# A change to a kernel

A Trainium2 kernel in raw Bass. Each change is traced through the code before it is run; then its result is given, and at the end why.

## The inputs

From the reference program:

~~~python
kernel_name = 'mk_vit_tower_cls_d2_tok_img256_r4_427aee'
~~~

The reference program's inputs, by name, type and shape:

~~~text
x: float32 [4, 3, 64, 64]
cls_tok: float32 [1, 1, 64]
L0_tok_ln1_g: float32 [192]
L0_tok_ln1_b: float32 [192]
L0_tok_W1: float32 [192, 64]
L0_tok_b1: float32 [64]
L0_tok_ln2_g: float32 [64]
L0_tok_ln2_b: float32 [64]
L0_tok_Wp1: float32 [64, 64]
L0_tok_bp1: float32 [64]
L0_tok_lnp_g: float32 [64]
L0_tok_lnp_b: float32 [64]
L0_tok_Wp2: float32 [64, 64]
L0_tok_bp2: float32 [64]
L0_attn_log_lambda_real: float32 [64]
L0_attn_lambda_imag: float32 [64]
L0_attn_log_dt: float32 [64]
L0_attn_B: float32 [64, 64]
L0_attn_C_real: float32 [64, 64]
L0_attn_C_imag: float32 [64, 64]
L0_ffn_Wq_pk: float32 [64, 512]
L0_ffn_pk_keys: float32 [2, 64, 8, 32]
L0_ffn_Wq: float32 [64, 512]
L0_ffn_keys_table: float32 [32768, 64]
L0_ffn_values_table: float32 [32768, 64]
L0_ffn_Wo: float32 [512, 64]
L1_attn_W1: float32 [64, 64]
L1_attn_W2: float32 [64, 64]
L1_attn_bias: float32 [64]
L1_attn_memory_weights: float32 [41, 64]
L1_ffn_Wr: float32 [64, 8]
L1_ffn_br: float32 [8]
L1_ffn_W1: float32 [8, 64, 64]
L1_ffn_b1: float32 [8, 64]
L1_ffn_g1: float32 [8, 64]
L1_ffn_be1: float32 [8, 64]
L1_ffn_m1: float32 [8, 64]
L1_ffn_v1: float32 [8, 64]
L1_ffn_W2: float32 [8, 64, 64]
L1_ffn_b2: float32 [8, 64]
L1_ffn_g2: float32 [8, 64]
L1_ffn_be2: float32 [8, 64]
L1_ffn_m2: float32 [8, 64]
L1_ffn_v2: float32 [8, 64]
L1_ffn_Wo: float32 [8, 64, 64]
L1_ffn_bo: float32 [8, 64]
~~~

## The kernel

This version passes the check below. Parts that the changes do not touch are left out, as marked.

~~~python
from collections import namedtuple
from contextlib import ExitStack
import concourse.bass as bass
from concourse import mybir
ALU = mybir.AluOpType
ACT = mybir.ActivationFunctionType
AX = mybir.AxisListType.X
F32 = mybir.dt.float32
BF16 = mybir.dt.bfloat16
NB = 4
D = 64
SEG = 64
REP = 3
T = 1 + REP * SEG
TOK = NB * SEG
FLAT = NB * (T - 1) + 1
CLS = FLAT - 1
TIMED = NB * T
HALF_F = [(0, 2 * (T - 1)), (2 * (T - 1), FLAT)]
HALF_T = [(0, 2 * T), (2 * T, TIMED)]
PATCH = 192
PC = PATCH // 2
EPS = 1e-5
TOP_LINKS = 13
BN_EPS = 1e-3
H = 8
NK = 64
TOPK = 16
DK = 32
GUARD = 60.0
SLACK = float(2 ** -22)
NEG = -3.0e38
STAIR = [TOPK // (a + 1) for a in range(TOPK)]
NCAND = sum(STAIR)
WIDE = FLAT + FLAT % 2
WH = WIDE // 2
TILE = 128
NTILE = (FLAT - 1) // TILE
JH = 32
CH = 16
GRP = 4
NTG = 2 * CH // GRP
ND, NE, NW = 4, 2, 4
HALF_CH = CH
Q_AT, QK_AT, VW_AT, PT_AT, Y_AT = 0, 2, 6, 10, 12
QS_AT, EXP_AT, VS_AT, PTS_AT = 2, 7, 9, 12
MASK_AT, REC_AT, RES_AT = 4, 8, 14
TAPS = 40
PAIRS = (TAPS + 2) // 2
E_ = 8
EP = E_ // 2
C64 = dict(tok_b1=0, ln2_g=1, ln2_b=2, bp1=3, lnp_g=4, lnp_b=5, bp2=6, cls=7, l1_bias=8, m0=9,
           Wp1=10, Wp2=74, BT2=138, W1=266, W2=330, Wr=394, end=402)
C128 = dict(lr=0, li=1, ldt=2, CriT=3, CirT=67, end=131)
CC = dict(ident=0, m0=TILE, m1=2 * TILE, end=2 * TILE + T)
MOE_P = 10
SEMS = """
in_x in_tokp in_p64 in_p128 in_const in_sel in_keys in_wqo in_moe in_moe_w in_fir
ones_ready pool_chain dve_chain top_chain
tok_mean tok_xc tok_sq tok_var tok_std tok_xn tok_z tok_zb tok_h tok_hb silu_e silu_out tok_o tok_ready cls_ready
ssm_exp ssm_n2 ssm_rn ssm_r2 ssm_r ssm_r0 ssm_rinv ssm_ri2 ssm_phase ssm_wc ssm_bx ssm_g ssm_q ssm_q2 ssm_y res_flat
pk_m pk_mc identb_ready sel_ready xst_ready sim_done sims_ready cut_e cut_es s0p_ready zinv_ready
s1h s1r s1m s1p_ready s0q_ready settled tr0_done tr0_read trz_done trz_read tr1_done tr1_read even_ready
b_ready d_ready e_ready w_ready w_used acc_read
tab0 tab1 tab2 tab3 tab4 tab5 tab6 tab7
timed_ready wst_ready kvh_ready q_done q_ready qk_done sc_ready nm_ready p_exp rec_ready p_ready pt_done pt_ready
vw_done vw_ready pv_done res_att
fir_w fir_pad fir_in fir_tot fir_tb fir_tbs fir_done res_fir
bn_sd bn_rec bn_ready
moe_feat moe_log moe_nm moe_le moe_gate moe_gt moe_gts moe_gb moe_gbs moe_h1 moe_a1 moe_h2 moe_a2 moe_w2g moe_y out_ready
out_done
""".split()
Semaphores = namedtuple("Semaphores", SEMS)
LN_SEMS = ("mean", "xc", "sq", "var", "std", "out")
LnSemaphores = namedtuple("LnSemaphores", LN_SEMS)
def tower(nc, xT, tokp, p64, p128, const, sel, pkw, table, wqo, fir, moe, moe_w, out):
    with ExitStack() as ctx:
        def sb(name, shape, dt=F32):
            return ctx.enter_context(nc.sbuf_tensor(name, shape, dt))
        ps = ctx.enter_context(nc.psum_tensor("ps", [128, 8, 512], F32))
        s = Semaphores(*[ctx.enter_context(nc.semaphore(n)) for n in SEMS])
        LN_BASE = dict(ln2=0, lnp=1, lns=2, lnf=3, lna=5, lnm=7)
        ln = LnSemaphores(*[ctx.enter_context(nc.semaphore("ln_" + n)) for n in LN_SEMS])
        kv = sb("kv", [128, H, WIDE])
        zbc = sb("zbc", [128, H, WIDE])
        rings = sb("rings", [128, (ND + NE + NW) * WIDE])
        taken = {}
        def part(region, shape, dt=F32, stage=0):
            flat = region.rearrange("p a b -> p (a b)") if region.ndim == 3 else region
            flat = flat if region.dtype == F32 else flat.bitcast(F32)
            n = 1
            for x in shape[1:]:
                n *= x
            words = n if dt == F32 else n // 2
            at = taken.get((region.name, stage), 0)
            taken[region.name, stage] = at + words
            assert at + words <= flat.shape[1]
            v = flat[0:shape[0], at:at + words]
            v = v if dt == F32 else v.bitcast(dt)
            names = "abcde"[:len(shape) - 1]
            if len(names) > 1:
                v = v.rearrange(f"p ({' '.join(names)}) -> p {' '.join(names)}",
                                **dict(zip(names[1:], shape[2:])))
            return v
        x_sb = part(zbc[:], [PC, 2, TOK])
        tokp_sb = sb("tokp_sb", [PC, 4 + 2 * D])
        p64_sb = sb("p64_sb", [D, C64["end"]])
        p128_sb = sb("p128_sb", [128, C128["end"]])
        const_sb = sb("const_sb", [128, CC["end"]])
        sel_sb = sb("sel_sb", [3 * JH, CH, 128], BF16)
        pkw_sb = part(zbc[:], [128, 2, 4, 64])
        fir_sb = sb("fir_sb", [128, PAIRS + 1 + 2 * D])
# ... lines 113 to 118 left out
        def col(name, n=1):
            return p64_sb[:, C64[name]:C64[name] + n]
        def par(name, n=1):
            return p128_sb[:, C128[name]:C128[name] + n]
        ident = const_sb[:, CC["ident"]:CC["ident"] + 128]
        mask0 = const_sb[:, CC["m0"]:CC["m0"] + TILE]
# ... lines 125 to 136 left out
        g_sb = part(kv[:], [128, NB, T])
        res = sb("res", [D, FLAT])
        x1 = part(zbc[:], [D, TOK + 1])
        x2 = sb("x2", [D, FLAT])
        m_sb = sb("m_sb", [D, 2 * H * NK])
        identb = sb("identb", [128, 128], BF16)
        xst = sb("xst", [D, 2, TILE])
        sim = part(rings[:], [128, 2, 2 * H, NK])
        rest_sims = part(kv[:], [128, 2 * H, NK], stage=1)
        top = part(rings[:], [128, 2 * H, TOPK])
        cand = part(kv[:], [128, 2, H, NCAND], stage=1)
        best = sb("best", [128, H, TOPK])
        cut = sb("cut", [128, 3, H])
        ez = sb("ez", [128, 2, H, TOPK])
        zinv = sb("zinv", [128, 2, H])
        s0p = part(rings[:], [128, 2, H, 2, NK])
        s1p = part(rings[:], [128, 2, 2 * H, 3, JH], BF16)
        s1r = part(rings[:], [128, 2 * H, JH])
        s0t = sb("s0t", [128, H, WIDE])
        s1t_all = sb("s1t", [128, 2 * H, WIDE], BF16)
        s1t = s1t_all[0:3 * JH]
        tab_sb = sb("tab_sb", [128, NTG, GRP, 128])
        ring = rings[:].rearrange("p (a n) -> p a n", n=WIDE)
        d_sb, e_sb, w_sb = ring[:, 0:ND], ring[:, ND:ND + NE], ring[:, ND + NE:ND + NE + NW]
        tab_in = [s.tab0, s.tab1, s.tab2, s.tab3, s.tab4, s.tab5, s.tab6, s.tab7]
        x2t = sb("x2t", [D, TIMED])
        rest = sb("rest", [D, TIMED])
        wqo_sb = sb("wqo_sb", [128, H, D])
        wst = sb("wst", [128, D])
        kvh = sb("kvh", [128, NB, T])
        q_sb = sb("q_sb", [D, NB, T])
        a0 = sb("a0", [TILE, NB, TILE])
        a1 = sb("a1", [T - TILE, NB, T])
        amax = sb("amax", [TILE, 2, NB])
        asum = sb("asum", [TILE, 2, NB])
        arec = sb("arec", [TILE, 2, NB])
        pt0 = sb("pt0", [TILE, NB, TILE])
        pt1 = sb("pt1", [TILE, NB, T - TILE])
        pt2 = sb("pt2", [T - TILE, NB, T - TILE])
        vw0 = sb("vw0", [TILE, NB, D])
        vw1 = sb("vw1", [T - TILE, NB, D])
        def settle(eng):
            eng.sem_inc(s.settled, 1)
        sel_in = part(rings[:], [3 * JH, CH, 128], stage=1)
        moew = part(s0t[:], [128, 5, E_ * D])
        xpad = part(s0t[:], [128, NB, TAPS + T])
        firw = part(s0t[:], [128, PAIRS, D])
        firm = part(s0t[:], [128, PAIRS])
        xl = part(s1t_all[:], [D, TIMED])
        h1 = part(s1t_all[:], [128, 2, NB, T])
        h2 = part(s1t_all[:], [128, 2, NB, T])
        gb = part(s1t_all[:], [128, EP, T])
        tot = sb("tot", [D, 3, NB])
        feat = sb("feat", [D, T])
        lg = sb("lg", [TILE, 3, 2, E_])
        lsum = sb("lsum", [TILE, 3, 2])
        gt = sb("gt", [E_, T])
        w1m, w2m, wom = moew[0:D, 0], moew[:, 1].rearrange("p (a k) -> p a k", a=EP), moew[:, 2].rearrange("p (a k) -> p a k", a=EP)
        bom, brm, e8m = moew[0:E_, 3, 0:D], moew[0:1, 3, D:D + E_], moew[0:E_, 4].rearrange("p (a k) -> p a k", a=EP)
        pe = act = dve = None
        nlink = [0]
        def link(ins):
            nlink[0] += 1
            ins.then_inc(s.dve_chain, 1)
            dve.wait_ge(s.dve_chain, nlink[0])
        def ln_pe(k, src, ready, need, parts, banks):
            for i, (a, b) in enumerate(parts):
                pe.wait_ge(ready, need[i])
                nc.tensor.matmul(ps[0:D, banks[0] + i, 0:b - a], ones64[:], src[:, a:b],
                                 start=True, stop=True).then_inc(ln.mean, 1)
            for i, (a, b) in enumerate(parts):
                pe.wait_ge(ln.sq, LN_BASE[k] + i + 1)
                nc.tensor.matmul(ps[0:D, banks[1] + i, 0:b - a], ones64[:], lnw[:, 1, a:b],
                                 start=True, stop=True).then_inc(ln.var, 1)
        def ln_act(k, parts, banks):
            for i, (a, b) in enumerate(parts):
                act.wait_ge(ln.xc, LN_BASE[k] + i + 1)
                nc.scalar.activation(lnw[:, 1, a:b], lnw[:, 0, a:b], ACT.Square).then_inc(ln.sq, 1)
            for i, (a, b) in enumerate(parts):
                act.wait_ge(ln.var, LN_BASE[k] + i + 1)
                nc.scalar.activation(lnw[:, 2, a:b], ps[0:D, banks[1] + i, 0:b - a], ACT.Sqrt,
                                     bias=eps_sb[0:D, 0:1]).then_inc(ln.std, 1)
        def ln_dve(k, src, dst, parts, banks, affine=None):
            for i, (a, b) in enumerate(parts):
                dve.wait_ge(ln.mean, LN_BASE[k] + i + 1)
                nc.vector.tensor_tensor(lnw[:, 0, a:b], src[:, a:b], ps[0:D, banks[0] + i, 0:b - a],
                                        ALU.subtract).then_inc(ln.xc, 1)
            for i, (a, b) in enumerate(parts):
# ... lines 225 to 227 left out
                if affine:
                    link(last)
                    last = nc.vector.tensor_scalar(dst[:, a:b], dst[:, a:b], affine[0], affine[1],
                                                   ALU.mult, ALU.add)
                last.then_inc(ln.out, 1)
        block = ctx.enter_context(nc.Block())
        @block.sync
        def _(sp):
# ... lines 236 to 244 left out
            with sp.Fori(0, H - 1) as h:
                for g in range(NTG):
                    sp.wait_ge(s.w_used, NW + h * 2 * CH + (g + 1) * GRP)
                    sp.dma_start(tab_sb[:, g], table[bass.ds((h + 1) * NTG + g, 1)]
                                 .rearrange("o p c k -> (o p) c k")).then_inc(tab_in[g], 16)
            sp.wait_ge(s.w_used, NW + H * 2 * CH)
            sp.dma_start(moew, moe_w).then_inc(s.in_moe_w, 16)
            for a, (lo, hi) in enumerate(HALF_T):
# ... lines 253 to 256 left out
        def _(pool):
            n = [0]
            def pl(ins):
                n[0] += 1
                ins.then_inc(s.pool_chain, 1)
                pool.wait_ge(s.pool_chain, n[0])
            nc.gpsimd.memset(onesp[:], 1.0 / PATCH)
            nc.gpsimd.memset(ones64[:], 1.0 / D)
# ... lines 265 to 268 left out
            def c(k):
                return sp_[:, k:k + 1]
            tt, ts, stt = nc.gpsimd.tensor_tensor, nc.gpsimd.tensor_scalar, nc.gpsimd.scalar_tensor_tensor
            pool.wait_ge(s.in_p128, 16)
            pool.wait_ge(s.ssm_exp, 2)
            pl(ts(c(DT), c(DT), 0.005, 0.1, ALU.max, ALU.min))
            pl(tt(c(AR), c(DT), c(EL), ALU.mult))
# ... lines 276 to 281 left out
            pl(tt(c(N2), c(OM), c(OM), ALU.mult))
            tt(c(N2), c(N2), c(AI2), ALU.add).then_inc(s.ssm_n2, 1)
            pl(tt(c(T1), c(AR2), c(AI2), ALU.add))
            pl(ts(c(T1), c(T1), -1.0, 1.0, ALU.mult, ALU.add))
            pl(tt(c(BRE), c(DT), c(OM), ALU.mult))
            pl(tt(c(BIM), c(DT), c(AI), ALU.mult))
            pool.wait_ge(s.ssm_rn, 1)
            pl(tt(c(ARE), c(T1), c(RN), ALU.mult))
            pl(tt(c(AIM), c(AI), c(RN), ALU.mult))
# ... lines 291 to 294 left out
            pl(tt(c(T1), c(AIM), c(AIM), ALU.mult))
            tt(c(R2), c(R2), c(T1), ALU.add).then_inc(s.ssm_r2, 1)
            pool.wait_ge(s.ssm_rinv, 1)
            pl(tt(c(T1), c(R2), c(RI), ALU.mult))
            pl(tt(c(R), c(R), c(T1), ALU.add))
            ts(c(R), c(R), 0.5, None, ALU.mult).then_inc(s.ssm_r, 1)
            pool.wait_ge(s.ssm_ri2, 1)
            pl(nc.gpsimd.memset(ph[:, 0, 0:1], 1.0))
            pl(nc.gpsimd.memset(ph[:, 1, 0:1], 0.0))
# ... lines 304 to 306 left out
            while m < T - 1:
                w = min(m, T - 1 - m)
                cm, sm = ph[:, 0, m:m + 1], ph[:, 1, m:m + 1]
                cs, ss = ph[:, 0, 1:1 + w], ph[:, 1, 1:1 + w]
                ts(pht[:, 0, 0:w], ss, sm, None, ALU.mult)
                pl(ts(pht[:, 1, 0:w], ss, cm, None, ALU.mult))
                ts(ph[:, 0, m + 1:m + 1 + w], cs, cm, None, ALU.mult)
                pl(ts(ph[:, 1, m + 1:m + 1 + w], cs, sm, None, ALU.mult))
                tt(ph[:, 0, m + 1:m + 1 + w], ph[:, 0, m + 1:m + 1 + w], pht[:, 0, 0:w], ALU.subtract)
                pl(tt(ph[:, 1, m + 1:m + 1 + w], ph[:, 1, m + 1:m + 1 + w], pht[:, 1, 0:w], ALU.add))
                m += w
            for lo, a, b, neg in ((0, BRE, BIM, False), (D, BIM, BRE, True)):
                q = slice(lo, lo + D)
                pl(ts(pin[q, :], ph[q, 0, :], sp_[q, a:a + 1], None, ALU.mult))
                pl(ts(pin2[q, :], ph[q, 1, :], sp_[q, b:b + 1], None, ALU.mult))
                last = tt(pin[q, :], pin[q, :], pin2[q, :], ALU.subtract if neg else ALU.add)
                pl(last) if lo == 0 else last.then_inc(s.ssm_phase, 1)
            pool.wait_ge(s.ssm_phase, 1)
            pl(ts(wcs[0:D, 0, :], p128_sb[0:D, C128["CriT"]:C128["CriT"] + D], 1.0, None, ALU.mult))
            pl(ts(wcs[D:128, 0, :], p128_sb[D:128, C128["CriT"]:C128["CriT"] + D], -1.0, None, ALU.mult))
            ts(wcs[:, 1, :], par("CirT", D), -1.0, None, ALU.mult).then_inc(s.ssm_wc, 1)
            pool.wait_ge(s.ssm_g, NB)
            nc.gpsimd.memset(vq[:, 1, CLS:CLS + 1], 0.0)
            tt(vq[:, 1, 0:CLS].rearrange("p (b t) -> p b t", b=NB), g_sb[:, :, 1:T],
               ph[:, 1, 1:T].unsqueeze(1).broadcast_to([128, NB, T - 1]), ALU.mult).then_inc(s.ssm_q2, 1)
            nc.gpsimd.memset(s0t[:, :, FLAT:WIDE], -1.0)
            nc.gpsimd.memset(s1t[:, :, FLAT:WIDE], 0.0).then_inc(s.even_ready, 1)
            def pieces(u, n, rows):
                pool.wait_ge(s.s1h, n + 1)
                pool.wait_ge(s.s1p_ready, n + 1)
                tt(s1r[0:rows], sim[0:rows, u, H:2 * H].rearrange("p h (j k) -> p (h j) k", j=2),
                   s1p[0:rows, u, :, 0], ALU.subtract).then_inc(s.s1r, 1)
                pool.wait_ge(s.s1m, n + 1)
                tt(s1p[0:rows, u, :, 2], s1r[0:rows], s1p[0:rows, u, :, 1], ALU.subtract).then_inc(s.s1p_ready, 1)
                pool.wait_ge(s.s0p_ready, n + 1)
                tt(s0p[0:rows, u, :, 1], sim[0:rows, u, 0:H], cut[0:rows, 2].unsqueeze(2).broadcast_to([rows, H, NK]),
                   ALU.subtract).then_inc(s.s0q_ready, 1)
            pool.sem_inc(s.s1p_ready, 1)
            with pool.Fori(0, NTILE // 2) as i:
                for u in range(2):
                    pieces(u, 2 * i + u, TILE)
            pieces(0, NTILE, 1)
            with pool.Fori(0, H) as h:
                pool.wait_ge(s.acc_read, h + 2)
                pool.wait_ge(s.vw_done, 2 * h + 1)
                kh, zh = kv[:, bass.ds(h, 1), :], zbc[:, bass.ds(h, 1), :]
                tt(kvh[:, :, 1:T], kh[:, :, 0:CLS].rearrange("p o (b t) -> p (o b) t", b=NB),
                   zh[:, :, 0:CLS].rearrange("p o (b t) -> p (o b) t", b=NB), ALU.mult)
                tt(kvh[:, :, 0:1], kh[:, :, CLS:FLAT].broadcast_to([128, NB, 1]),
                   zh[:, :, CLS:FLAT].broadcast_to([128, NB, 1]), ALU.mult).then_inc(s.kvh_ready, 1)
                for a in range(2):
                    b2 = slice(2 * a, 2 * a + 2)
                    pool.wait_ge(s.rec_ready, 2 * h + a + 1)
                    tt(a0[:, b2], a0[:, b2], arec[:, 0, b2].unsqueeze(2).broadcast_to([TILE, 2, TILE]), ALU.mult)
                    tt(a1[:, b2], a1[:, b2], arec[0:T - TILE, 1, b2].unsqueeze(2).broadcast_to([T - TILE, 2, T]),
                       ALU.mult).then_inc(s.p_ready, 1)
            pool.wait_ge(s.bn_rec, 1)
            prm = moe_sb[:].rearrange("p a (l k) -> p a l k", l=2)
            pl(tt(bn[:, 0], prm[:, :, :, 1], bn[:, 0], ALU.mult))
            pl(tt(bn[:, 2], prm[:, :, :, 0], prm[:, :, :, 3], ALU.subtract))
            pl(tt(bn[:, 2], bn[:, 2], bn[:, 0], ALU.mult))
            tt(bn[:, 1], bn[:, 2], prm[:, :, :, 2], ALU.add).then_inc(s.bn_ready, 1)
            pool.wait_ge(s.in_fir, 16)
            pool.wait_ge(s.w_used, NW + H * 2 * CH)
            nc.gpsimd.memset(xpad[:, :, 0:TAPS + 1], 0.0)
            pl(ts(firm, fir_sb[:, 0:PAIRS], fir_sb[:, PAIRS:PAIRS + 1], None, ALU.subtract))
            pl(tt(firw, firm.unsqueeze(2).broadcast_to([128, PAIRS, D]),
                  fir_sb[:, PAIRS + 1:PAIRS + 1 + D].unsqueeze(1).broadcast_to([128, PAIRS, D]), ALU.mult))
            pl(nc.gpsimd.memset(firw[D:128, PAIRS - 1], 0.0))
            nc.gpsimd.tensor_copy(firw[0:D, 0], fir_sb[0:D, PAIRS + 1 + D:PAIRS + 1 + 2 * D]).then_inc(s.fir_w, 1)
        @block.scalar
        def _(act_):
            nonlocal act
            act = act_
            act.wait_ge(s.ones_ready, 1)
            act.wait_ge(s.tok_xc, 1)
            nc.scalar.activation(tk[:, 1], tk[:, 0], ACT.Square).then_inc(s.tok_sq, 1)
            act.wait_ge(s.in_p128, 16)
            nc.scalar.activation(sp_[:, 0:1], par("lr"), ACT.Exp).then_inc(s.ssm_exp, 1)
            nc.scalar.activation(sp_[:, 1:2], par("ldt"), ACT.Exp).then_inc(s.ssm_exp, 1)
# ... lines 387 to 390 left out
            nc.scalar.activation(tz[:, 0], ps[0:D, 2, 0:TOK], ACT.Identity, bias=col("tok_b1")).then_inc(s.tok_zb, 1)
            nc.scalar.copy(u_sb[:, TOK:TOK + 1], col("cls")).then_inc(s.cls_ready, 1)
            act.wait_ge(s.ssm_r2, 1)
            nc.scalar.activation(sp_[:, 13:14], sp_[:, 12:13], ACT.Sqrt).then_inc(s.ssm_r0, 1)
# ... lines 395 to 403 left out
            act.wait_ge(s.in_sel, 16)
            nc.scalar.copy(sel_sb[:], sel_in).then_inc(s.sel_ready, 1)
            act.wait_ge(s.in_moe, 16)
            nc.scalar.activation(bn[:, 3], moe_sb[:].rearrange("p a (l k) -> p a l k", l=2)[:, :, :, 4], ACT.Sqrt,
                                 bias=eps_sb[:, 1:2]).then_inc(s.bn_sd, 1)
            act.wait_ge(s.in_const, 16)
            nc.scalar.copy(identb[:], ident).then_inc(s.identb_ready, 1)
            mv = m_sb[:].rearrange("p (g q k) -> p g q k", g=4, q=4)
            for q in range(4):
                act.wait_ge(s.pk_m, q + 1)
                nc.scalar.copy(mv[:, :, q], ps[0:D, 4 * (q % 2) + q // 2, 0:4 * NK].rearrange("p (g k) -> p g k", g=4)
                               ).then_inc(s.pk_mc, 1)
            ln_act("lnf", HALF_F, (3, 5))
            def stage_tile(u, lo, rows):
                nc.scalar.copy(xst[:, u, 0:rows], x2[:, lo]).then_inc(s.xst_ready, 1)
            def scores_out(u, n, rows):
                act.wait_ge(s.sim_done, n + 1)
                for k in range(2):
                    nc.scalar.copy(sim[0:rows, u, 8 * k:8 * k + 8], ps[0:rows, k, :].rearrange("p (h k) -> p h k", k=NK)
                                   ).then_inc(s.sims_ready, 1)
                act.wait_ge(s.sims_ready, 2 * n + 2)
                nc.scalar.copy(s1p[0:rows, u, :, 0], sim[0:rows, u, H:2 * H].rearrange("p h (j k) -> p (h j) k", j=2)
                               ).then_inc(s.s1h, 1)
                act.wait_ge(s.s1r, n + 1)
                nc.scalar.copy(s1p[0:rows, u, :, 1], s1r[0:rows]).then_inc(s.s1m, 1)
            def turned_out(n, lo, rows):
                act.wait_ge(s.cut_e, n + 1)
                nc.scalar.activation(ez[0:rows, 1], ez[0:rows, 0], ACT.Exp).then_inc(s.cut_es, 1)
                act.wait_ge(s.tr0_done, n + 1)
                nc.scalar.copy(s0t[:, :, lo], ps[:, 2:4, :].rearrange("p a (h k) -> p (a h) k", h=4)[:, :, 0:rows]
                               ).then_inc(s.tr0_read, 1)
                act.wait_ge(s.tr1_done, n + 1)
                nc.scalar.copy(s1t[:, :, lo], ps[0:3 * JH, 6:8, :].bitcast(BF16).rearrange("p a (h k) -> p (a h) k", h=8)[:, :, 0:rows]
                               ).then_inc(s.tr1_read, 1)
                act.wait_ge(s.trz_done, n + 1)
                nc.scalar.copy(zbc[:, :, lo], ps[:, 4:6, :].rearrange("p a (h k) -> p (a h) k", h=4)[:, :, 0:rows]
                               ).then_inc(s.trz_read, 1)
# ... lines 441 to 443 left out
            with act.Fori(0, NTILE // 2 - 1) as i:
                for u in range(2):
                    n = 2 * i + u
                    stage_tile(1 - u, bass.ds((n + 1) * TILE, TILE), TILE)
                    scores_out(1 - u, n + 1, TILE)
                    turned_out(n, bass.ds(n * TILE, TILE), TILE)
            n = NTILE - 2
            stage_tile(1, slice(n * TILE + TILE, CLS), TILE)
            scores_out(1, n + 1, TILE)
            turned_out(n, slice(n * TILE, n * TILE + TILE), TILE)
            stage_tile(0, slice(CLS, FLAT), 1)
            scores_out(0, NTILE, 1)
            turned_out(n + 1, slice(n * TILE + TILE, CLS), TILE)
            turned_out(NTILE, slice(CLS, FLAT), 1)
            def head_weights(h):
                act.wait_ge(s.vw_done, 2 * h + 1)
                nc.scalar.copy(wst[:].unsqueeze(1), wqo_sb[:, bass.ds(h, 1), :]).then_inc(s.wst_ready, 1)
            def queries_out(h, a):
                act.wait_ge(s.q_done, 2 * h + a + 1)
                nc.scalar.mul(q_sb[:, 2 * a:2 * a + 2].rearrange("p b t -> p (b t)"), ps[0:D, 6, 0:2 * T],
                              float(D) ** -0.5).then_inc(s.q_ready, 1)
            def values_out(h, a):
                act.wait_ge(s.vw_done, 2 * h + a + 2)
                nc.scalar.copy(vw0[:, 2 * a:2 * a + 2], ps[:, 6, 0:2 * D].rearrange("p (b e) -> p b e", b=2))
                nc.scalar.copy(vw1[:, 2 * a:2 * a + 2],
                               ps[0:T - TILE, 6, 2 * D:4 * D].rearrange("p (b e) -> p b e", b=2)
                               ).then_inc(s.vw_ready, 1)
            def prob_exps(h, a):
                act.wait_ge(s.nm_ready, 2 * h + a + 1)
                for b in range(2 * a, 2 * a + 2):
                    nc.scalar.activation(a0[:, b], a0[:, b], ACT.Exp, bias=amax[:, 0, b:b + 1],
                                         accum_out=asum[:, 0, b:b + 1])
                    last = nc.scalar.activation(a1[:, b], a1[:, b], ACT.Exp, bias=amax[0:T - TILE, 1, b:b + 1],
                                                accum_out=asum[0:T - TILE, 1, b:b + 1])
                last.then_inc(s.p_exp, 1)
            def probs_out(h, a):
                n1, b2 = T - TILE, slice(2 * a, 2 * a + 2)
                act.wait_ge(s.pt_done, 2 * h + a + 1)
                nc.scalar.copy(pt0[:, b2], ps[:, 6, 0:2 * TILE].rearrange("p (b i) -> p b i", b=2))
                nc.scalar.copy(pt1[:, b2], ps[:, 6, 2 * TILE:2 * T].rearrange("p (b i) -> p b i", b=2))
                nc.scalar.copy(pt2[:, b2], ps[0:n1, 7, 0:2 * n1].rearrange("p (b i) -> p b i", b=2)
                               ).then_inc(s.pt_ready, 1)
            def attend(h, c):
                a, k = c // HALF_CH, c % HALF_CH
                if c == 0:
                    head_weights(h)
                for at, step in ((QS_AT, queries_out), (EXP_AT, prob_exps), (VS_AT, values_out), (PTS_AT, probs_out)):
                    if k == at:
                        step(h, a)
            def sums_out(h):
                act.wait_ge(s.w_used, NW + (h + 1) * 2 * CH)
                nc.scalar.copy(kv[:, bass.ds(h, 1), :].rearrange("p o (a n) -> p (o a) n", a=2),
                               ps[:, 4:6, 0:WH]).then_inc(s.acc_read, 1)
            def exps(h, before):
                for c in range(2 * CH):
                    act.wait_ge(s.d_ready, h * 2 * CH + c + 1)
                    nc.scalar.activation(e_sb[:, c % NE], d_sb[:, c % ND], ACT.Exp).then_inc(s.e_ready, 1)
                    if before is not None:
                        if c == 1:
                            sums_out(before)
                        attend(before, c)
            act.wait_ge(s.in_wqo, 16)
            exps(0, None)
            with act.Fori(0, H - 1) as i:
                exps(i + 1, i)
            sums_out(H - 1)
            for c in range(2 * CH):
                attend(H - 1, c)
            ln_act("lna", HALF_T, (2, 4))
            act.wait_ge(s.fir_w, 1)
            for a in range(2):
                act.wait_ge(ln.out, LN_BASE["lna"] + a + 1)
                nc.scalar.copy(xpad[0:D, 2 * a:2 * a + 2, TAPS:TAPS + T],
                               xl[:, 2 * a * T:(2 * a + 2) * T].rearrange("p (b t) -> p b t", b=2)).then_inc(s.fir_in, 1)
            act.wait_ge(s.fir_tb, 1)
            nc.scalar.activation(tot[:, 2], ps[0:D, 6, 0:NB], ACT.Identity, bias=col("l1_bias")).then_inc(s.fir_tbs, 1)
            ln_act("lnm", HALF_T, (2, 4))
            act.wait_ge(s.moe_nm, 1)
            for f, rows in ((0, TILE), (1, T - TILE)):
                last = nc.scalar.activation(lg[0:rows, 1, f], lg[0:rows, 0, f], ACT.Exp, bias=lsum[0:rows, 0, f:f + 1],
                                            accum_out=lsum[0:rows, 1, f:f + 1])
            last.then_inc(s.moe_le, 1)
            act.wait_ge(s.bn_ready, 1)
            for p in range(EP):
# ... lines 528 to 534 left out
                if p == 0:
                    act.wait_ge(s.moe_gt, 1)
                    nc.scalar.copy(gt[:], ps[0:E_, 7, 0:T]).then_inc(s.moe_gts, 1)
                    act.wait_ge(s.moe_gb, 1)
                    nc.scalar.copy(gb.rearrange("p (c a) t -> p c (a t)", c=2), ps[:, 6:8, 0:2 * T]).then_inc(s.moe_gbs, 1)
        @block.vector
        def _(dve_):
# ... lines 542 to 544 left out
            dve.wait_ge(s.tok_mean, 1)
            nc.vector.tensor_tensor(tk[:, 0], x_sb[:], ps[0:PC, 0, 0:TOK].unsqueeze(1).broadcast_to([PC, 2, TOK]),
                                    ALU.subtract).then_inc(s.tok_xc, 1)
            dve.wait_ge(s.tok_std, 1)
# ... lines 549 to 552 left out
            for c in range(2):
                nc.vector.tensor_scalar(tk[:, 3, c], tk[:, 3, c], tokp_sb[:, c:c + 1], tokp_sb[:, 2 + c:3 + c],
                                        ALU.mult, ALU.add).then_inc(s.tok_xn, 1)
            dve.wait_ge(s.ssm_n2, 1)
            nc.vector.reciprocal(sp_[:, 8:9], sp_[:, 7:8]).then_inc(s.ssm_rn, 1)
# ... lines 558 to 586 left out
            for b in range(NB):
                nc.vector.tensor_tensor_scan(g_sb[:, b], sp_[:, 13:14].broadcast_to([128, T]), v[:, b], 0.0,
                                             ALU.mult, ALU.add).then_inc(s.ssm_g, 1)
            dve.wait_ge(s.ssm_g, NB)
            nc.vector.tensor_copy(vq[:, 0, CLS:CLS + 1], g_sb[:, 0, 0:1])
# ... lines 592 to 609 left out
            def shaped(ap):
                return ap.rearrange("p (b t) -> p b t", b=NB)
# ... lines 612 to 616 left out
            def best_tile(u, n, rows):
                k = [0]
                sm, tp = sim[0:rows, u], top[0:rows]
                def lk(ins):
                    k[0] += 1
                    ins.then_inc(s.top_chain, 1)
                    dve.wait_ge(s.top_chain, n * TOP_LINKS + k[0])
                    settle(dve)
# ... lines 625 to 670 left out
                nc.vector.tensor_tensor(s0p[0:rows, u, :, 0], sm[:, 0:H],
                                        cut[0:rows, 2].unsqueeze(2).broadcast_to([rows, H, NK]),
                                        ALU.subtract).then_inc(s.s0p_ready, 1)
                dve.wait_ge(s.cut_es, n + 1)
                lk(nc.vector.reduce_sum(cut[0:rows, 0], ez[0:rows, 1], AX))
                nc.vector.reciprocal(zinv[0:rows, u], cut[0:rows, 0]).then_inc(s.zinv_ready, 1)
                assert k[0] == TOP_LINKS
            with dve.Fori(0, NTILE // 2) as i:
                for u in range(2):
                    best_tile(u, 2 * i + u, TILE)
            best_tile(0, NTILE, 1)
            dve.sem_inc(s.w_used, NW)
            dve.wait_ge(s.even_ready, 1)
            dve.wait_ge(s.tr0_read, NTILE + 2)
            def add(h, c):
                dve.wait_ge(s.b_ready, h * 2 * CH + c + 1)
                nc.vector.tensor_tensor(d_sb[:, c % ND].rearrange("p (a n) -> p a n", a=2),
                                        ps[:, 2 * (c % 2):2 * (c % 2) + 2, 0:WH],
                                        s0t[:, bass.ds(h, 1), :].rearrange("p o (a n) -> p (o a) n", a=2),
                                        ALU.add).then_inc(s.d_ready, 1)
            def weigh(h, c):
                dve.wait_ge(s.e_ready, h * 2 * CH + c + 1)
                dve.wait_ge(s.w_used, h * 2 * CH + c + 1)
                nc.vector.scalar_tensor_tensor(w_sb[:, c % NW], d_sb[:, c % ND], 0.0, e_sb[:, c % NE],
                                               ALU.is_ge, ALU.mult).then_inc(s.w_ready, 1)
            def mask_scores(h, a):
                n1, b2 = T - TILE, slice(2 * a, 2 * a + 2)
                dve.wait_ge(s.qk_done, 2 * h + a + 1)
                nc.vector.tensor_tensor(a0[:, b2], ps[:, 6, 0:2 * TILE].rearrange("p (b j) -> p b j", b=2),
                                        mask0.unsqueeze(1).broadcast_to([TILE, 2, TILE]), ALU.add)
                nc.vector.tensor_tensor(a1[:, b2], ps[0:n1, 7, 0:2 * T].rearrange("p (b j) -> p b j", b=2),
                                        mask1.unsqueeze(1).broadcast_to([n1, 2, T]), ALU.add).then_inc(s.sc_ready, 1)
                dve.wait_ge(s.sc_ready, 2 * h + a + 1)
                nc.vector.tensor_reduce(amax[:, 0, b2], a0[:, b2], AX, ALU.max, negate=True)
                nc.vector.tensor_reduce(amax[0:n1, 1, b2], a1[:, b2], AX, ALU.max, negate=True).then_inc(s.nm_ready, 1)
            def invert_sums(h, a):
                n1, b2 = T - TILE, slice(2 * a, 2 * a + 2)
                dve.wait_ge(s.p_exp, 2 * h + a + 1)
                nc.vector.reciprocal(arec[:, 0, b2], asum[:, 0, b2])
                nc.vector.reciprocal(arec[0:n1, 1, b2], asum[0:n1, 1, b2]).then_inc(s.rec_ready, 1)
            def to_residual(h, a):
                lo, hi = HALF_T[a]
                dve.wait_ge(s.pv_done, 2 * h + a + 1)
                nc.vector.tensor_tensor(rest[:, lo:hi], rest[:, lo:hi], ps[0:D, 7, 0:2 * T], ALU.add).then_inc(s.res_att, 1)
            def attend(h, c):
                for at, step in ((MASK_AT, mask_scores), (REC_AT, invert_sums), (RES_AT, to_residual)):
                    if c % HALF_CH == at:
                        step(h, c // HALF_CH)
            def head(h, before, last):
                for c in range(2 * CH):
                    if c < 2 * CH - 1:
                        add(h, c + 1)
                    elif not last:
                        add(h + 1, 0)
                    weigh(h, c)
                    if before is not None:
                        attend(before, c)
            add(0, 0)
            head(0, None, False)
            with dve.Fori(0, H - 2) as i:
                head(i + 1, i, False)
            head(H - 1, H - 2, True)
            for c in range(2 * CH):
                attend(H - 1, c)
            ln_dve("lna", rest, xl, HALF_T, (2, 4))
            dve.wait_ge(s.fir_w, 1)
            for a in range(2):
                dve.wait_ge(ln.out, LN_BASE["lna"] + a + 1)
                nc.vector.tensor_copy(xpad[D:128, 2 * a:2 * a + 2, TAPS + 1:TAPS + T],
                                      xl[:, 2 * a * T:(2 * a + 2) * T].rearrange("p (b t) -> p b t", b=2)[:, :, 0:T - 1]
                                      ).then_inc(s.fir_pad, 1)
            link(nc.vector.reduce_sum(tot[:, 0], shaped(xl), AX))
            nc.vector.tensor_scalar(tot[:, 1], tot[:, 0], col("m0"), None, ALU.mult).then_inc(s.fir_tot, 1)
            dve.wait_ge(s.fir_tbs, 1)
            for b in range(NB):
                if b % 2 == 0:
                    dve.wait_ge(s.fir_done, b // 2 + 1)
                r = rest[:, b * T:(b + 1) * T]
                nc.vector.scalar_tensor_tensor(r, ps[0:D, b // 2, (b % 2) * T:(b % 2 + 1) * T], tot[:, 2, b:b + 1], r,
                                               ALU.add, ALU.add).then_inc(s.res_fir, 1)
            ln_dve("lnm", rest, xl, HALF_T, (2, 4))
            dve.wait_ge(ln.out, LN_BASE["lnm"] + 2)
            nc.vector.reduce_sum(feat[:], shaped(xl).rearrange("p b t -> p t b"), AX).then_inc(s.moe_feat, 1)
            dve.wait_ge(s.moe_log, 1)
            for f, rows in ((0, TILE), (1, T - TILE)):
                link(nc.vector.tensor_scalar(lg[0:rows, 0, f], ps[0:rows, 6, f * E_:(f + 1) * E_], 1.0 / NB, None, ALU.mult))
                last = nc.vector.tensor_reduce(lsum[0:rows, 0, f:f + 1], lg[0:rows, 0, f], AX, ALU.max, negate=True)
            last.then_inc(s.moe_nm, 1)
            dve.wait_ge(s.moe_le, 1)
            for f, rows in ((0, TILE), (1, T - TILE)):
                link(nc.vector.reciprocal(lsum[0:rows, 2, f:f + 1], lsum[0:rows, 1, f:f + 1]))
                nc.vector.tensor_scalar(lg[0:rows, 2, f], lg[0:rows, 1, f], lsum[0:rows, 2, f:f + 1], None,
                                        ALU.mult).then_inc(s.moe_gate, 1)
            dve.wait_ge(s.moe_gbs, 1)
            for p in range(EP):
                dve.wait_ge(s.moe_a2, p + 1)
                nc.vector.tensor_tensor(h2[:, p % 2], h2[:, p % 2], gb[:, p].unsqueeze(1).broadcast_to([128, NB, T]),
                                        ALU.mult).then_inc(s.moe_w2g, 1)
            dve.wait_ge(s.moe_y, EP)
            for a, (lo, hi) in enumerate(HALF_T):
                nc.vector.tensor_tensor(rest[:, lo:hi], rest[:, lo:hi], ps[0:D, 4 + a, 0:2 * T], ALU.add
                                        ).then_inc(s.out_ready, 1)
        @block.tensor
        def _(pe_):
# ... lines 775 to 818 left out
            def scores(u, n, rows):
                pe.wait_ge(s.xst_ready, n + 1)
                pe.wait_ge(s.sims_ready, 2 * n)
                for k in range(2):
                    last = mm(ps[0:rows, k, :], xst[:, u, 0:rows], m_sb[:, 512 * k:512 * k + 512], start=True, stop=True)
                last.then_inc(s.sim_done, 1)
            def turn(u, n, rows):
# ... lines 826 to 840 left out
                pe.wait_ge(s.trz_read, n + 1)
                for h in range(H):
                    last = mm(ps[:, 4 + h // 4, (h % 4) * 128:(h % 4) * 128 + rows],
                              zinv[0:rows, u, h:h + 1].broadcast_to([rows, 128]), ident[0:rows, 0:rows],
                              start=True, stop=True)
                last.then_inc(s.trz_done, 1)
            pe.wait_ge(s.identb_ready, 1)
            for read in (s.tr0_read, s.tr1_read, s.trz_read):
                pe.sem_inc(read, 1)
            scores(0, 0, TILE)
            with pe.Fori(0, NTILE // 2 - 1) as i:
                for u in range(2):
                    scores(1 - u, 2 * i + u + 1, TILE)
                    turn(u, 2 * i + u, TILE)
            scores(1, NTILE - 1, TILE)
            turn(0, NTILE - 2, TILE)
            scores(0, NTILE, 1)
            turn(1, NTILE - 1, TILE)
            turn(0, NTILE, 1)
            pe.wait_ge(s.sel_ready, 1)
            pe.wait_ge(s.even_ready, 1)
            pe.wait_ge(s.trz_read, NTILE + 2)
            def spread(h, c, free):
                if free:
                    pe.wait_ge(s.d_ready, h * 2 * CH + c - 1)
                for a in range(2):
                    last = mm(ps[:, 2 * (c % 2) + a, 0:WH], sel_sb[:, c % CH],
                              s1t[:, bass.ds(2 * h + c // CH, 1), a * WH:(a + 1) * WH], start=True, stop=True)
                last.then_inc(s.b_ready, 1)
            def gather(h, c):
                if c == 0:
                    pe.wait_ge(s.acc_read, h + 1)
                if c % GRP == 0:
                    pe.wait_ge(tab_in[c // GRP], 16 * (h + 1))
                pe.wait_ge(s.w_ready, h * 2 * CH + c + 1)
                for a in range(2):
                    last = mm(ps[:, 4 + a, 0:WH], tab_sb[:, c // GRP, c % GRP], w_sb[:, c % NW, a * WH:(a + 1) * WH],
                              start=(c == 0), stop=(c == 2 * CH - 1))
                last.then_inc(s.w_used, 1)
            n1 = T - TILE
            def queries(h, a):
                if a == 0:
                    pe.wait_ge(s.wst_ready, h + 1)
                    settle(pe)
                lo, hi = HALF_T[a]
                mm(ps[0:D, 6, 0:2 * T], wst[0:D], x2t[:, lo:hi], start=True, stop=True).then_inc(s.q_done, 1)
            def key_scores(h, a):
                pe.wait_ge(s.q_ready, 2 * h + a + 1)
                pe.wait_ge(s.res_att, 2 * h + a + 1)
                if a == 0:
                    pe.wait_ge(s.kvh_ready, h + 1)
                for b in range(2):
                    mm(ps[:, 6, b * TILE:(b + 1) * TILE], q_sb[:, 2 * a + b, 0:TILE], kvh[0:D, 2 * a + b, 0:TILE],
                       start=True, stop=True)
                for b in range(2):
                    last = mm(ps[0:n1, 7, b * T:(b + 1) * T], q_sb[:, 2 * a + b, TILE:T], kvh[0:D, 2 * a + b],
                              start=True, stop=True)
                last.then_inc(s.qk_done, 1)
            def values(h, a):
                pe.wait_ge(s.sc_ready, 2 * h + a + 1)
                for b in range(2):
                    mm(ps[:, 6, b * D:(b + 1) * D], kvh[D:128, 2 * a + b, 0:TILE], wst[D:128], start=True, stop=True)
                for b in range(2):
                    at = 2 * D + b * D
                    last = mm(ps[0:n1, 6, at:at + D], kvh[D:128, 2 * a + b, TILE:T], wst[D:128], start=True, stop=True)
                last.then_inc(s.vw_done, 1)
            def turn_probs(h, a):
                pe.wait_ge(s.vw_ready, 2 * h + a + 1)
                pe.wait_ge(s.p_ready, 2 * h + a + 1)
                for b in range(2):
                    at = 2 * TILE + b * n1
                    nc.tensor.transpose(ps[:, 6, b * TILE:(b + 1) * TILE], a0[:, 2 * a + b], ident)
                    nc.tensor.transpose(ps[:, 6, at:at + n1], a1[:, 2 * a + b, 0:TILE], ident[0:n1, 0:n1])
                    last = nc.tensor.transpose(ps[0:n1, 7, b * n1:(b + 1) * n1], a1[:, 2 * a + b, TILE:T], ident[0:n1, 0:n1])
                last.then_inc(s.pt_done, 1)
            def output(h, a):
                pe.wait_ge(s.pt_ready, 2 * h + a + 1)
                settle(pe)
                for b in range(2):
                    y = ps[0:D, 7, b * T:(b + 1) * T]
                    mm(y[:, 0:TILE], vw0[:, 2 * a + b], pt0[:, 2 * a + b], start=True, stop=True)
                    mm(y[:, TILE:T], vw0[:, 2 * a + b], pt1[:, 2 * a + b], start=True, stop=False)
                    last = mm(y[:, TILE:T], vw1[:, 2 * a + b], pt2[:, 2 * a + b], start=False, stop=True)
                last.then_inc(s.pv_done, 1)
            def attend(h, c):
                for at, step in ((Q_AT, queries), (QK_AT, key_scores), (VW_AT, values), (PT_AT, turn_probs), (Y_AT, output)):
                    if c % HALF_CH == at:
                        step(h, c // HALF_CH)
            def pe_head(h, before, last):
                for c in range(2 * CH):
                    if c < 2 * CH - 3:
                        spread(h, c + 3, True)
                    elif not last:
                        spread(h + 1, c - (2 * CH - 3), True)
                    gather(h, c)
                    if before is not None:
                        attend(before, c)
# ... lines 938 to 965 left out
            def layer1(p):
                if p:
                    pe.wait_ge(s.moe_a1, p)
                for a, (lo, hi) in enumerate(HALF_T):
                    last = mm(ps[:, a, 0:2 * T], w1m[:, p * 128:(p + 1) * 128], xl[:, lo:hi], start=True, stop=True)
                last.then_inc(s.moe_h1, 1)
# ... lines 972 to 1003 left out
def layouts(inp):
# ... lines 1005 to 1012 left out
    BT = f["L0_attn_B"].T
# ... lines 1014 to 1060 left out
def kernel(**inputs):
# ... lines 1062 to 1067 left out
    for name, a in layouts(inputs).items():
        arrays[f"in_{name}"] = a
        args[name] = nc.dram_tensor(f"in_{name}", a.shape, _mybir.dt.from_np(a.dtype), kind="ExternalInput").ap()
    out = nc.dram_tensor("out", (D, TIMED), F32, kind="ExternalOutput").ap()
# ... lines 1072 to 1075 left out
~~~

## The check

Each version is built for the chip and then run in the instruction-level simulator with its race detector on. The run must end, and the outputs must be finite and agree with the reference within bounds. A version can fail by a data race, a semaphore race, a deadlock, NaN or inf, wrong values, a read of memory that it has not written, or a refusal by the build. The simulator fills memory that was never written with NaN and refuses most reads of bytes that still belong to an earlier tile.

## Change 1, to the kernel above

~~~diff
--- before.py
+++ after.py
@@ -41,6 +41,9 @@
 GRP = 4
 NTG = 2 * CH // GRP
 ND, NE, NW = 4, 2, 4
+POOL_EVERY = 4
+PCH = 2 * CH // POOL_EVERY
+VCH = 2 * CH - PCH
 HALF_CH = CH
 Q_AT, QK_AT, VW_AT, PT_AT, Y_AT = 0, 2, 6, 10, 12
 QS_AT, EXP_AT, VS_AT, PTS_AT = 2, 7, 9, 12
@@ -61,7 +64,7 @@
 ssm_exp ssm_n2 ssm_rn ssm_r2 ssm_r ssm_r0 ssm_rinv ssm_ri2 ssm_phase ssm_wc ssm_bx ssm_g ssm_q ssm_q2 ssm_y res_flat
 pk_m pk_mc identb_ready sel_ready xst_ready sim_done sims_ready cut_e cut_es s0p_ready zinv_ready
 s1h s1r s1m s1p_ready s0q_ready settled tr0_done tr0_read trz_done trz_read tr1_done tr1_read even_ready
-b_ready d_ready e_ready w_ready w_used acc_read
+b_ready bs_ready dp_ready d_ready e_ready w_ready w_used acc_read
 tab0 tab1 tab2 tab3 tab4 tab5 tab6 tab7
 timed_ready wst_ready kvh_ready q_done q_ready qk_done sc_ready nm_ready p_exp rec_ready p_ready pt_done pt_ready
 vw_done vw_ready pv_done res_att
@@ -158,6 +161,7 @@
         tab_sb = sb("tab_sb", [128, NTG, GRP, 128])
         ring = rings[:].rearrange("p (a n) -> p a n", n=WIDE)
         d_sb, e_sb, w_sb = ring[:, 0:ND], ring[:, ND:ND + NE], ring[:, ND + NE:ND + NE + NW]
+        bs_sb = sb("bs_sb", [128, 2, WH])
         tab_in = [s.tab0, s.tab1, s.tab2, s.tab3, s.tab4, s.tab5, s.tab6, s.tab7]
         x2t = sb("x2t", [D, TIMED])
         rest = sb("rest", [D, TIMED])
@@ -177,6 +181,10 @@
         vw1 = sb("vw1", [T - TILE, NB, D])
         def settle(eng):
             eng.sem_inc(s.settled, 1)
+        def pool_adds(c):
+            return c % POOL_EVERY == POOL_EVERY - 1
+        def nth(h, c):
+            return h * PCH + c // POOL_EVERY + 1 if pool_adds(c) else h * VCH + c - c // POOL_EVERY + 1
         sel_in = part(rings[:], [3 * JH, CH, 128], stage=1)
         moew = part(s0t[:], [128, 5, E_ * D])
         xpad = part(s0t[:], [128, NB, TAPS + T])
@@ -346,7 +354,12 @@
                 for u in range(2):
                     pieces(u, 2 * i + u, TILE)
             pieces(0, NTILE, 1)
-            with pool.Fori(0, H) as h:
+            def pool_add(h, c):
+                pool.wait_ge(s.bs_ready, nth(h, c))
+                pool.wait_ge(s.w_used, h * 2 * CH + c + 1)
+                settle(pool)
+                tt(d_sb[:, c % ND], bs_sb[:].rearrange("p a n -> p (a n)").unsqueeze(1), s0t[:, bass.ds(h, 1), :], ALU.add).then_inc(s.dp_ready, 1)
+            def normed_kv(h):
                 pool.wait_ge(s.acc_read, h + 2)
                 pool.wait_ge(s.vw_done, 2 * h + 1)
                 kh, zh = kv[:, bass.ds(h, 1), :], zbc[:, bass.ds(h, 1), :]
@@ -354,12 +367,28 @@
                    zh[:, :, 0:CLS].rearrange("p o (b t) -> p (o b) t", b=NB), ALU.mult)
                 tt(kvh[:, :, 0:1], kh[:, :, CLS:FLAT].broadcast_to([128, NB, 1]),
                    zh[:, :, CLS:FLAT].broadcast_to([128, NB, 1]), ALU.mult).then_inc(s.kvh_ready, 1)
-                for a in range(2):
-                    b2 = slice(2 * a, 2 * a + 2)
-                    pool.wait_ge(s.rec_ready, 2 * h + a + 1)
-                    tt(a0[:, b2], a0[:, b2], arec[:, 0, b2].unsqueeze(2).broadcast_to([TILE, 2, TILE]), ALU.mult)
-                    tt(a1[:, b2], a1[:, b2], arec[0:T - TILE, 1, b2].unsqueeze(2).broadcast_to([T - TILE, 2, T]),
-                       ALU.mult).then_inc(s.p_ready, 1)
+            def normed_probs(h, a):
+                b2 = slice(2 * a, 2 * a + 2)
+                pool.wait_ge(s.rec_ready, 2 * h + a + 1)
+                tt(a0[:, b2], a0[:, b2], arec[:, 0, b2].unsqueeze(2).broadcast_to([TILE, 2, TILE]), ALU.mult)
+                tt(a1[:, b2], a1[:, b2], arec[0:T - TILE, 1, b2].unsqueeze(2).broadcast_to([T - TILE, 2, T]),
+                   ALU.mult).then_inc(s.p_ready, 1)
+            def attend(h, c):
+                if c == 1:
+                    normed_kv(h)
+                if c % HALF_CH == REC_AT:
+                    normed_probs(h, c // HALF_CH)
+            def pool_head(h, before):
+                for c in range(2 * CH):
+                    if pool_adds(c):
+                        pool_add(h, c)
+                    if before is not None:
+                        attend(before, c)
+            pool_head(0, None)
+            with pool.Fori(0, H - 1) as i:
+                pool_head(i + 1, i)
+            for c in range(2 * CH):
+                attend(H - 1, c)
             pool.wait_ge(s.bn_rec, 1)
             prm = moe_sb[:].rearrange("p a (l k) -> p a l k", l=2)
             pl(tt(bn[:, 0], prm[:, :, :, 1], bn[:, 0], ALU.mult))
@@ -496,8 +525,13 @@
                                ps[:, 4:6, 0:WH]).then_inc(s.acc_read, 1)
             def exps(h, before):
                 for c in range(2 * CH):
-                    act.wait_ge(s.d_ready, h * 2 * CH + c + 1)
+                    act.wait_ge(s.dp_ready if pool_adds(c) else s.d_ready, nth(h, c))
+                    if pool_adds(c):
+                        act.wait_ge(s.w_ready, h * 2 * CH + c - 1)
                     nc.scalar.activation(e_sb[:, c % NE], d_sb[:, c % ND], ACT.Exp).then_inc(s.e_ready, 1)
+                    if pool_adds(c + 2):
+                        act.wait_ge(s.b_ready, h * 2 * CH + c + 3)
+                        nc.scalar.copy(bs_sb[:], ps[:, 2 * (c % 2):2 * (c % 2) + 2, 0:WH]).then_inc(s.bs_ready, 1)
                     if before is not None:
                         if c == 1:
                             sums_out(before)
@@ -719,7 +753,8 @@
             def head(h, before, last):
                 for c in range(2 * CH):
                     if c < 2 * CH - 1:
-                        add(h, c + 1)
+                        if not pool_adds(c + 1):
+                            add(h, c + 1)
                     elif not last:
                         add(h + 1, 0)
                     weigh(h, c)
@@ -862,7 +897,7 @@
             pe.wait_ge(s.trz_read, NTILE + 2)
             def spread(h, c, free):
                 if free:
-                    pe.wait_ge(s.d_ready, h * 2 * CH + c - 1)
+                    pe.wait_ge(s.bs_ready if pool_adds(c - 2) else s.d_ready, nth(h, c - 2))
                 for a in range(2):
                     last = mm(ps[:, 2 * (c % 2) + a, 0:WH], sel_sb[:, c % CH],
                               s1t[:, bass.ds(2 * h + c // CH, 1), a * WH:(a + 1) * WH], start=True, stop=True)
~~~

### Trace

1. Hunks in order.
 - Constants: POOL_EVERY=4, PCH=32/4=8, VCH=24.
 - SEMS gains bs_ready and dp_ready.
 - bs_sb, [128, 2, WH] fp32 in SBUF.
 - pool_adds(c) and nth(h, c), the wait counts.
 - Pool: the old `Fori(0, H)` is split into pool_add, normed_kv, normed_probs, attend and pool_head. It touches d_sb, bs_sb, s0t, kvh, a0, a1, w_used and dp_ready.
 - ScalarE `exps`: wait on dp_ready or d_ready, an extra w_ready wait, and a copy of PSUM banks 2,3 to bs_sb.
 - VectorE `head`: skips add for pool chunks.
 - TensorE `spread`: waits on bs_ready or d_ready.

2. Sizes. FLAT=4*192+1=769, WIDE=770, WH=385. bs_sb takes 770*4=3080 bytes per partition. Lines 113 to 118 and 125 to 136 are left out and hold allocations, so the total cannot be formed. The growth is small, but a residual space risk stays.

3. Does `nth` count correctly? Pool chunks are 3, 7, ..., 31. nth(0,3)=1, nth(0,7)=2, nth(0,31)=8, nth(1,3)=9. VectorE chunks: nth(0,0)=1, nth(0,2)=3, nth(0,4)=4-1+1=4, nth(0,30)=30-7+1=24, nth(1,0)=25. Both are gapless. Negative arguments arise from `spread(h + 1, c - (2 * CH - 3), True)`. At c=29, nth(h+1,-2): -2%4=2, so d_ready, (h+1)*24-2+1+1=(h+1)*24, exactly chunk (h,30). At c=30, nth(h+1,-1): -1%4=3, so bs_ready, (h+1)*8-1+1, exactly chunk (h,31). Python floor division makes both right.

4. Is every d_ready increment matched? `if not pool_adds(c + 1): add(h, c + 1)` skips 3, 7, ..., 31. At c=31 the `elif` issues add(h+1,0). That is 24 adds per head, equal to VCH. The first spreads and the end of the TensorE loop lie in lines 938 to 965, left out.

5. bs_sb handoff. At c=1, 5, ..., 29, ScalarE runs `act.wait_ge(s.b_ready, h * 2 * CH + c + 3)`, the count of chunk c+2. It then copies banks 2*(c%2)=2 and 3; chunk c+2 is odd, so the same banks. Could the copy overwrite bs_sb before the pool has read the former chunk? Before c=5 writes chunk 7, iteration 3 waited on dp_ready for chunk 3. Before (h,1), iteration (h-1,31) waited for chunk 31. One buffer suffices.

6. PSUM. Can TensorE refill banks 2,3 during the ScalarE copy? spread(h,5) waits bs_ready for chunk 3; spread(h,3) waits d_ready for chunk 1, so VectorE's read of chunk 1 is over. VectorE meanwhile reads only even banks 0,1, or chunk 5 after the refill. The Trainium skill's PSUM page says two engines on one bank and quadrant collide, reads included; these waits keep ScalarE and VectorE apart on banks 2,3. After the last head, the LayerNorm reuse of bank 2 follows gather(7,31), which follows weigh, exp(31), dp_ready and so the copy.

7. d_sb slot 3. Pool writes it for each pool chunk; former readers are exp(c-4) and weigh(c-4). `pool.wait_ge(s.w_used, h * 2 * CH + c + 1)`: with the initial `dve.sem_inc(s.w_used, NW)` of 4, this means c-3 gathers of the head, so gather(c-4) has finished, after weigh(c-4) and exp(c-4). At (0,3) the value 4 is the initial increment alone. Slot 3 covers ring words 2310 to 3079, over s0p. Its last reader is TensorE's turn, and bs_ready follows b_ready of spread(0,3), which comes after the turns and the trz_read wait. The slot is free.

8. e_sb has two slots. Previously d_ready(c) also implied weigh(c-2). For a pool chunk that implication is gone; the replacement is `act.wait_ge(s.w_ready, h * 2 * CH + c - 1)`, which counts weigh(c-2). For c=4, add(4) is issued in iteration 3, after weigh(2), so d_ready still serves. weigh(3) reads pool-written d_sb after e_ready(3), which follows dp_ready.

9. s0t read by Pool: ScalarE's turned_out and Pool's own memset wrote it. Pool reaches pool_add through bs_ready, from b_ready, from TensorE after `even_ready` and `trz_read`. The DMA of moew over s0t waits for every gather, hence for pool_add(7,31). Ordered both ways.

10. Operand legality of `tt(d_sb[:, c % ND], ...unsqueeze(1), s0t[:, bass.ds(h, 1), :])`. All operands are SBUF, so the ban on GpSimd touching PSUM is respected by staging in bs_sb. The inputs are [128,1,770]; the output is [128,770], the same 770 elements in the same order. Other elementwise lines match ranks; whether the builder objects to a missing unit dimension is not shown.

11. Deadlock, first trip. Head 0: spread(3) needs add(1), issued at VectorE c=0 before weigh(0). ScalarE copies after exp(1). Pool adds 3, exp(3) follows, spread(5) waits only on bs_ready. Nothing closes a loop.

12. Middle trip with `before`. ScalarE at c=1 copies chunk 3 before sums_out. b_ready for 3 is issued by spread(h,3), ahead of gather(h,0), which waits on acc_read; so no cycle. Pool c=1 normed_kv waits acc_read, then adds 3. key_scores at TensorE c=2 needs kvh_ready, supplied. Pool c=7 adds; c=8 normed_probs waits rec_ready from VectorE c=8, which needs p_exp from ScalarE c=7, which needs pool chunk 7 already issued. Chunk 11 comes after it and needs gather(7). TensorE turn_probs at c=10 needs p_ready from c=8 and vw_ready from ScalarE c=9; ScalarE c=9 copies chunk 11 from spread at TensorE c=8. The same pattern holds at c=23 to 28.

13. Last trip. Copy at c=29 needs spread(31) from TensorE c=28, after turn_probs at c=26, fed by Pool c=24. Then Pool's final attend(H-1) runs normed_kv with acc_read 9, given by `sums_out(H - 1)`, and the two normed_probs. The removed loop's waits on acc_read, vw_done and rec_ready all reappear with the same counts.

14. Semaphore discipline: bs_ready rises only on ScalarE, dp_ready only on Pool, w_ready only on VectorE. On w_used, the VectorE increment precedes every Pool wait through add(1) and bs_ready. `settled` is never waited on in the printed lines.

15. Forecast: a pass is likely. The riskiest new access is Pool's write to d_sb slot 3, closed by the w_used wait; the e_sb overwrite is closed by the new w_ready wait. Remaining doubt is a build refusal over the output rank or the space that cannot be summed.

Verdict before the run: it passes the check (chance of passing: 80 in 100).

### Result

The version passed the check.

## Why change 1 passed

A near version failed with a data race:

~~~text
RaceCondition: Single-core race (core 0)
WRITE(rings) without proper synchronization with prior op READ(rings) which is DVE instruction #673, but this WRITE is only synchronized with DVE instructions through #672.
Prior Instruction I-1667 : DVE TensorScalarPtr wait:S[w_used]>=2 out=[dt.float32@rings_set+5390:[[7700, 128], [1, 770]]] in=[dt.float32@rings_set+770:[[7700, 128], [1, 770]], 0, dt.float32@rings_set+3850:[[7700, 128], [1, 770]]] op0=AluOpType.is_ge reverse0=False op1=AluOpType.mult reverse1=False apply_transpose=False is_tensor_scalar_addr=False is_scalar_tensor_tensor=True is_tensor_tensor_scan=False negate_second_output=False  update:S[w_ready]++1
[cut]
~~~

From that version to this one:

~~~diff
--- before.py
+++ after.py
@@ -527,4 +527,6 @@
                 for c in range(2 * CH):
                     act.wait_ge(s.dp_ready if pool_adds(c) else s.d_ready, nth(h, c))
+                    if pool_adds(c):
+                        act.wait_ge(s.w_ready, h * 2 * CH + c - 1)
                     nc.scalar.activation(e_sb[:, c % NE], d_sb[:, c % ND], ACT.Exp).then_inc(s.e_ready, 1)
                     if pool_adds(c + 2):
~~~

The riskiest place was the two-slot `e_sb`. Exp of chunk c overwrites `e_sb[:, c % NE]`, which `weigh` of chunk c-2 reads. In the kernel before the change, every exp waited on `d_ready`; VectorE issued `add(h, c)` just after `weigh(h, c - 2)`, so that wait also covered the read.

For every fourth chunk the new code waits on `dp_ready`, which Pool raises, so the cover is lost. `act.wait_ge(s.w_ready, h * 2 * CH + c - 1)` restores it: c-1 weighs of the head are numbers 0 to c-2.

The near version differs only in those two lines. Its prior read has `wait:S[w_used]>=2`, output 5390 = 7 × 770 (`w_sb` slot 1) and inputs 770 and 3850 = 5 × 770 (`d_sb` slot 1, `e_sb` slot 1): this is `weigh(0, 1)`. The message cuts off the writer; likely it is exp of chunk 3 into `e_sb` slot 1. Its missing instruction, #673, fits: exp of chunk 2 had waited for `add(0, 2)`, which VectorE issues just before `weigh(0, 1)`. With the line, chunk 3 waits for `w_ready` 2.

The deciding rule, that an overwrite must be ordered after the last read, comes from the code and the message.

On a chip. No chip run of this version is shown, and a pass in the simulator leaves that open.

The trace in hindsight. Step 8 decided it: it names the lost implication and the `w_ready` count that replaces it, which the near run confirms. Step 7 rests on the partly left-out `turn` for the last reader of `s0p`; step 13's "acc_read 9" needs one increment beyond the eight of `sums_out`, in lines left out; step 4 leaves the first spreads and the end of the TensorE loop unseen. The pass settles the doubts of steps 2 and 10: the build accepted the SBUF total and the [128,770] output beside [128,1,770] inputs.

To carry over. When some producers of a ring move to another engine, check which older reads the former producer's semaphore also covered through that engine's order, and recount the wait that must now cover the slot's last reader.
